# A change to a kernel

A Trainium2 kernel in Tile for eight cores. Each change is traced through the code before it is run; then its result is given, and at the end why.

## The inputs

From the reference program:

~~~python
kernel_name = 'mk_conv_preact_d1_conv_nchw384_r2_1af4f1'
_drawn_inputs = setup_float32
def setup_float32(seed: int=0):
    np.random.seed(seed)
    _w = jnp.asarray
    def _rec_inputs():
        import jax
        import jax.numpy as jnp
        _gk = jax.random.key(0)
        x = -0.0003483 + 1 * jax.random.normal(jax.random.fold_in(_gk, 1), (16, 192, 48, 48), jnp.float32)
        return x
    x = _rec_inputs()
    def _L0_conv_setup():
        import jax, jax.numpy as jnp
        import numpy as np
        EPS = 1e-12
        key = jax.random.key(0)
        k1, k2, k3 = jax.random.split(key, 3)
        b, c, H, W = (16, 192, 48, 48)
        heads = 8
        x = jax.random.normal(k1, (b, c, H, W), dtype=jnp.float32)
        w_qkv = jax.random.normal(k2, (c, 3 * c), dtype=jnp.float32) / np.sqrt(c)
        temperature = jnp.ones((1, heads, 1, 1), dtype=jnp.float32)
        w_out = jax.random.normal(k3, (c, c), dtype=jnp.float32) / np.sqrt(c)
        b_out = jnp.zeros((c,), dtype=jnp.float32)
        return {'x': x, 'w_qkv': w_qkv, 'temperature': temperature, 'w_out': w_out, 'b_out': b_out}
    _L0_conv_all = _L0_conv_setup()
    _L0_conv_in = {k: v for k, v in _L0_conv_all.items() if k in ('w_qkv', 'temperature', 'w_out', 'b_out')}
    del _L0_conv_all
    return {'x': x, 'L0_conv_w_qkv': _L0_conv_in['w_qkv'], 'L0_conv_temperature': _L0_conv_in['temperature'], 'L0_conv_w_out': _L0_conv_in['w_out'], 'L0_conv_b_out': _L0_conv_in['b_out']}
def setup_float32(seed=0):
    import zlib
    import numpy as np
    out = dict(_drawn_inputs(seed))
    spreads = {'L0_conv_temperature': (1.0, 0.2), 'L0_conv_b_out': (0.0, 0.1)}
    factors = {}
    for name, (base, spread) in spreads.items():
        noise = np.random.default_rng([zlib.crc32(name.encode()), seed]).standard_normal(out[name].shape)
        drawn = base * np.exp(spread * noise) if base else spread * noise
        out[name] = jnp.asarray(drawn.astype(out[name].dtype))
    for name, factor in factors.items():
        out[name] = (out[name] * factor).astype(out[name].dtype)
    return out
def setup_inputs():
    return {k: jnp.asarray(v).astype(jnp.bfloat16) for k, v in setup_float32(0).items()}
~~~

## The kernel

This version passes the check below.

~~~python
import numpy as np
import ml_dtypes
from concourse import mybir
from concourse import bass
from concourse.masks import make_identity
from concourse.libnrt import (
    PhysicalAddress,
    get_dma_mask_from_physical,
    logical_to_physical_core_id,
)
BF = mybir.dt.bfloat16
F32 = mybir.dt.float32
ALU = mybir.AluOpType
ACTF = mybir.ActivationFunctionType
ENG = mybir.EngineType
AX = mybir.AxisListType
PSUM = bass.MemoryType.PSUM
NB = 2
N = 2304
CH = 96
NBLK = N // 128
CUTS = ((0, 320, 768, 1280, 1792, N), (0, 448, 1088, 1728, N))
NQ = N // 4
PIECES = ((0, 256), (256, NQ))
STEPS = ((0, 2), (2, 4), (4, 6), (6, 8), (8, 9))
FOUR = ((1,), (4, 5), (2, 3), (6, 7))
THREE = ((1,), (4, 5), (2, 3, 6, 7))
ONE = ((1, 2, 3, 4, 5, 6, 7),)
GROUPS = ((FOUR, FOUR, FOUR, THREE, THREE), (FOUR, THREE, THREE, ONE))
LSC = 2.0**24
BIG = 2.0**46
RMAX = 1e12 / 4096.0
ROWK = float(np.sqrt(N / 72.0))
def input_shard_spec():
    return {"x": (("core_a", "core_b", "hbm"), None, None, None)}
def _senders(arm):
    base = arm.logical - arm.logical % 8
    dst = logical_to_physical_core_id(base, arm.node_id_4)
    masks = {}
    for r in range(1, 8):
        src = logical_to_physical_core_id(base + r, arm.node_id_4)
        masks[r] = get_dma_mask_from_physical(src, dst)
    pa = PhysicalAddress.from_phys(dst, node_id=arm.node_id_4)
    return masks, dict(pid=pa.pnc, routing_id=pa.rid)
def _constants(nc):
    ident = np.eye(CH, dtype=np.float32)
    grp = np.arange(CH) // 6
    same = (grp[:, None] == grp[None, :]).astype(np.float32)
    f32 = np.zeros((128, 4 * CH), np.float32)
    f32[0:CH, 0:CH] = ident
    f32[0:CH, CH : 2 * CH] = same / 6.0
    f32[:, 2 * CH :] = (np.arange(128)[:, None] % 32 == np.arange(192)[None, :] // 6) / 6.0
    hsel = (np.arange(CH)[None, :] // 24 == np.arange(4)[:, None]).astype(np.float32)
    b16 = np.zeros((CH, 3 * CH + 386), np.float32)
    b16[:, 0:CH] = same
    b16[:, CH : 2 * CH] = same - 12.0 * ident
    b16[0, 2 * CH : 3 * CH] = 1.0
    b16[1:5, 2 * CH : 3 * CH] = hsel
    for t in range(2):
        b16[0, (3 + t) * CH : (4 + t) * CH] = -BIG
        b16[1:5, (3 + t) * CH : (4 + t) * CH] = BIG * hsel
    b16[0, 5 * CH :] = 2.0**-87
    bf = lambda a: np.ascontiguousarray(a).astype(ml_dtypes.bfloat16)
    return (
        nc.inline_tensor(np.ascontiguousarray(f32), name="tab_f32"),
        nc.inline_tensor(bf(b16), name="tab_b16"),
    )
def kernel(tc, ins, outs):
    nc = tc.nc
    x, wqkv, temp = ins["x"], ins["L0_conv_w_qkv"], ins["L0_conv_temperature"]
    wout, bout = ins["L0_conv_w_out"], ins["L0_conv_b_out"]
    xv = x.rearrange("b (t p) h w -> b p t (h w)", t=2)
    ov = outs[0].rearrange("(r b) (t p) h w -> b p r t (h w)", b=NB, t=2)
    tab_f, tab_b = _constants(nc)
    with (
        tc.sbuf_pool(name="cst", bufs=1) as cst,
        tc.sbuf_pool(name="big", bufs=1) as big,
        tc.sbuf_pool(name="wk", bufs=1) as wk,
        tc.tile_pool(name="ps", bufs=2, space=PSUM) as ps,
    ):
        recv = []
        for b in range(NB):
            for p in range(len(CUTS[b]) - 1):
                w = CUTS[b][p + 1] - CUTS[b][p]
                recv.append(
                    [big.tile([CH, len(g), 2, w], BF, name=f"recv{b}_{p}_{g[0]}") for g in GROUPS[b][p]]
                )
        flat = [t for row in recv for t in row]
        identb = cst.tile([CH, CH], BF, name="identb")
        make_identity(nc, identb[:])
        xall = [big.tile([CH, 2, N + 2], BF, name=f"x{b}") for b in range(NB)]
        xs = [t[:, :, 2 : N + 2] for t in xall]
        xq = big.tile([128, 6, NQ], BF, name="xq")
        xqv = x[0].rearrange("(c j) h w -> c j (h w)", j=6).rearrange("c j (g n) -> g c j n", g=4)
        for k, (a, e) in enumerate(PIECES):
            for g in range(4):
                (nc.sync, nc.scalar)[g % 2].dma_start(
                    out=xq[32 * g : 32 * (g + 1), :, a:e], in_=xqv[g, :, :, a:e]
                )
        nc.scalar.preload_act_table_set("natural_log_exp_and_others")
        tf = cst.tile([128, 4 * CH], F32, name="tf")
        nc.sync.dma_start(out=tf[:], in_=tab_f[:])
        tb = cst.tile([CH, 3 * CH + 386], BF, name="tb")
        nc.sync.dma_start(out=tb[:], in_=tab_b[:])
        nc.sync.dma_start(out=xs[1][:, :, 0:512], in_=xv[1, :, :, 0:512])
        wsb = cst.tile([CH, 2, 576], BF, name="wsb")
        nc.sync.dma_start(out=wsb[:], in_=wqkv.rearrange("(t p) j -> p t j", t=2))
        tmp = cst.tile([CH, 8], BF, name="tmp")
        bo = cst.tile([1, 192], BF, name="bo")
        with nc.allow_non_contiguous_dma(reason="eight values on every partition"):
            nc.scalar.dma_start(
                out=tmp[:], in_=temp.rearrange("a h c d -> a (h c d)").to_broadcast([CH, 8])
            )
        nc.scalar.dma_start(out=bo[:], in_=bout.rearrange("(a j) -> a j", a=1))
        nc.scalar.dma_start(out=xs[1][:, :, 512:1280], in_=xv[1, :, :, 512:1280])
        nc.sync.dma_start(out=xs[1][:, :, 1280:N], in_=xv[1, :, :, 1280:N])
        for a, e in ((0, 768), (768, N)):
            nc.sync.dma_start(out=xs[0][:, :, a:e], in_=xv[0, :, :, a:e])
        wo = cst.tile([CH, 2, 192], BF, name="wo")
        nc.sync.dma_start(out=wo[:], in_=wout.rearrange("(t p) j -> p t j", t=2))
        identf = tf[0:CH, 0:CH]
        bd = tf[0:CH, CH : 2 * CH]
        sel = tf[:, 2 * CH :]
        rowc = tb[:, 0 : 2 * CH].rearrange("p (k c) -> p k c", k=2)
        warm = cst.tile([128, 256], BF, name="warm")
        nc.vector.memset(warm[:], 0.0)
        xtq = big.tile([128, NBLK // 2, 193, 2], BF, name="xtq")
        nc.vector.memset(xtq[:, :, 192, :], 1.0)
        xt1 = big.tile([128, NBLK, 193], BF, name="xt1")
        xts = [None, xt1]
        ones = cst.tile([CH, CH], BF, name="ones")
        nc.gpsimd.memset(ones[:], 1.0)
        epsc = cst.tile([CH, 2], F32, name="epsc")
        nc.gpsimd.memset(epsc[:], 1e-5)
        res = [
            [
                big.tile([CH, 2, CUTS[b][p + 1] - CUTS[b][p]], BF, name=f"res{b}_{p}")
                for p in range(len(CUTS[b]) - 1)
            ]
            for b in range(NB)
        ]
        wvt = cst.tile([CH, 2, 192], BF, name="wvt")
        wkt = cst.tile([CH, 2, 192], BF, name="wkt")
        for i in range(2):
            nc.gpsimd.tensor_tensor(
                wkt[:, i].rearrange("p (h d) -> p h d", h=8),
                wsb[:, i, 192:384].rearrange("p (h d) -> p h d", h=8),
                tmp[:].rearrange("p (h a) -> p h a", a=1).to_broadcast([CH, 8, 24]),
                ALU.mult,
            )
        ga, gb = [None, None], [None, None]
        class Unit:
            def __init__(self, b, k, m):
                self.b, self.k, self.m = b, k, m
            def tr(self, tag="py"):
                self.pt = ps.tile([128, 2, 2, CH], BF, name="pt", tag=tag, bufs=2)
                for j in range(self.m):
                    for t in range(2):
                        nc.tensor.transpose(
                            self.pt[:, j, t, :],
                            xs[self.b][:, t, (self.k + j) * 128 : (self.k + j + 1) * 128],
                            identb[:],
                        )
            def ev(self, eng):
                dst = xts[self.b][:, self.k : self.k + self.m, 0:192]
                src = self.pt[:, 0 : self.m].rearrange("p m t c -> p m (t c)")
                if eng == "v":
                    nc.vector.tensor_copy(dst, src)
                else:
                    nc.scalar.copy(dst, src)
            def mm(self, lo=0, hi=2):
                b, xt = self.b, xts[self.b]
                if self.k == 0 and lo == 0:
                    ga[b] = ps.tile([CH, 193], F32, name="ga", tag="ga", bufs=1)
                    gb[b] = ps.tile([CH, 193], F32, name="gb", tag="gb", bufs=1)
                for j in range(self.k + lo, self.k + min(hi, self.m)):
                    sp = j == NBLK - 1
                    nc.tensor.matmul(
                        ga[b][:], lhsT=xt[:, j, 0:CH], rhs=xt[:, j], start=j == 0, stop=sp,
                        skip_group_check=True,
                    )
                    nc.tensor.matmul(
                        gb[b][:, CH:193], lhsT=xt[:, j, CH:192], rhs=xt[:, j, CH:193],
                        start=j == 0, stop=sp, skip_group_check=True,
                    )
        units = [[Unit(b, 2 * u, 2) for u in range(NBLK // 2)] for b in range(NB)]
        def dummy(k, w=128):
            wp = ps.tile([128, 256], F32, name="wp", tag="t", bufs=2)
            for _ in range(k):
                nc.tensor.matmul(
                    wp[:, 0:w], lhsT=warm[:, 0:128], rhs=warm[:, 0:w], start=True, stop=True
                )
        def pv_tr():
            pv[0] = ps.tile([CH, 2, 2, CH], BF, name="pv", tag="py", bufs=2)
            for t in range(2):
                for ct in range(2):
                    nc.tensor.transpose(
                        pv[0][:, t, ct, :],
                        wsb[:, ct, 384 + CH * t : 384 + CH * (t + 1)],
                        identb[:],
                    )
        def pv_ev():
            nc.vector.tensor_copy(wvt[:].rearrange("p t (c k) -> p t c k", c=2), pv[0][:])
        pv = [None]
        def chain(b, at):
            a, bb = ga[b], gb[b]
            sb = wk.tile([CH, 2], BF, name="sb")
            mv = wk.tile([CH, 2, 2], F32, name="mv")
            raw = wk.tile([CH, CH], F32, name="raw")
            so = ps.tile([CH, 2, 2], F32, name="so", tag="sm", bufs=2)
            if b == 0:
                for k in (2, 0, 1):
                    for t in range(2):
                        nc.tensor.matmul(
                            so[:, 1, t : t + 1], lhsT=sel[:, CH * t : CH * (t + 1)],
                            rhs=sqa[:, k : k + 1], start=k == 2 and t == 0, stop=False,
                            skip_group_check=True,
                        )
            else:
                nc.tensor.matmul(
                    so[:, 1], lhsT=bd, rhs=epsc[:], start=True, stop=False, skip_group_check=True
                )
            at("pre")
            for dst in (mv[:, 0], sb):
                nc.vector.tensor_scalar(dst[:, 0:1], a[:, 192:193], 1.0 / N, None, ALU.mult)
                nc.vector.tensor_scalar(dst[:, 1:2], bb[:, 192:193], 1.0 / N, None, ALU.mult)
            nc.scalar.copy(raw[:], a[:, CH:192])
            if b == 1:
                junk = wk.tile([CH, CH], BF, name="junk")
                for t, g in enumerate((a[:, 0:CH], bb[:, CH:192])):
                    nc.vector.scalar_tensor_tensor(
                        junk[:], g, 1.0 / N, identf, ALU.mult, ALU.mult,
                        accum_out=mv[:, 1, t : t + 1],
                    )
            rp = ps.tile([1, 2, 2, CH], F32, name="rp", tag="sm", bufs=2)
            for t in range(2):
                nc.tensor.matmul(
                    rp[:, :, t, :], lhsT=sb[:, t : t + 1], rhs=rowc, start=True, stop=True,
                    skip_group_check=True,
                )
            at("rp")
            for k in range(b + 1):
                nc.tensor.matmul(
                    so[:, k], lhsT=bd, rhs=mv[:, k], start=False, stop=k == b,
                    skip_group_check=True,
                )
            nc.tensor.matmul(
                bb[:, 0:CH], lhsT=raw[:], rhs=identf, start=False, stop=False,
                skip_group_check=True,
            )
            at("stats")
            rw = wk.tile([1, 2, 2, CH], BF, name="rw")
            nc.scalar.activation(rw[:], rp[:], ACTF.Copy, scale=ROWK)
            at("so")
            dv = wk.tile([CH, 2], F32, name="dv")
            mq = wk.tile([CH, 2], F32, name="mq")
            for t in range(2):
                nc.vector.tensor_scalar(
                    mq[:, t : t + 1], so[:, 0, t : t + 1], so[:, 0, t : t + 1],
                    so[:, 1, t : t + 1], ALU.mult, ALU.subtract,
                )
            nc.vector.tensor_scalar(xall[b][:, :, 1], so[:, 0, :], -1.0, None, ALU.mult)
            nc.scalar.activation(dv[:], mq[:], ACTF.Ln, scale=-1.0)
            nc.scalar.activation(dv[:], dv[:], ACTF.Exp, scale=-0.5)
            at("var")
            for k in range(2):
                ra, rb = rw[:, k], rw[:, 1 - k]
                nc.tensor.matmul(
                    a[:, 0:192], lhsT=ra[:, 0], rhs=rb.rearrange("p t c -> p (t c)"),
                    start=False, stop=k == 1, skip_group_check=True,
                )
                nc.tensor.matmul(
                    bb[:, 0:192], lhsT=ra[:, 1], rhs=rb.rearrange("p t c -> p (t c)"),
                    start=False, stop=k == 1, skip_group_check=True,
                )
            gs = wk.tile([CH, 2, 192], BF, name="gs")
            nc.vector.tensor_copy(gs[:, 0], a[:, 0:192])
            nc.scalar.copy(gs[:, 1], bb[:, 0:192])
            dw = wk.tile([CH, 2, 384], BF, name="dw")
            dk = wk.tile([CH, 2, 192], BF, name="dk")
            nc.vector.tensor_scalar(dw[:, 0, 192:384], wsb[:, 0, 192:384], dv[:, 0:1], None, ALU.mult)
            nc.scalar.mul(dw[:, 1, 192:384], wsb[:, 1, 192:384], dv[:, 1:2])
            for i in range(2):
                nc.vector.tensor_scalar(
                    dw[:, i, 0:192], wsb[:, i, 0:192], dv[:, i : i + 1], None, ALU.mult
                )
                (nc.vector if b else nc.gpsimd).tensor_scalar(
                    dk[:, i], wkt[:, i], dv[:, i : i + 1], None, ALU.mult
                )
            at("gs")
            tk = ps.tile([CH, 2, 192], F32, name="tk", tag="t", bufs=2)
            tps = [ps.tile([CH, 192], F32, name="tp", tag=g, bufs=2) for g in ("t", "sm")]
            for dst, c in (((tk[:, 0], tk[:, 1]), 192), (tps, 0)):
                for i in range(2):
                    for j in range(2):
                        nc.tensor.matmul(
                            dst[i][:], lhsT=gs[:, j, CH * i : CH * (i + 1)],
                            rhs=dw[:, j, c : c + 192], start=j == 0, stop=j == 1,
                            skip_group_check=True,
                        )
            sp = ps.tile([CH, 386], F32, name="sp", tag="sm", bufs=2)
            nc.tensor.matmul(
                sp[:], lhsT=tb[0:5, 2 * CH : 3 * CH], rhs=tb[0:5, 3 * CH :],
                start=True, stop=False, skip_group_check=True,
            )
            at("T")
            tq = wk.tile([CH, 2, 192], BF, name="tq")
            prk = wk.tile([CH, 2, 192], BF, name="prk")
            prq = wk.tile([CH, 2, 192], BF, name="prq")
            nc.vector.tensor_tensor(prk[:], tk[:], dw[:, :, 192:384], ALU.mult)
            for i in range(2):
                nc.scalar.copy(tq[:, i], tps[i][:])
                nc.vector.tensor_tensor(prq[:, i], tq[:, i], dw[:, i, 0:192], ALU.mult)
            at("pr")
            for i in range(2):
                for t in range(2):
                    nc.tensor.matmul(
                        sp[:, 384 + t : 385 + t],
                        lhsT=prk[:, i, CH * t : CH * (t + 1)], rhs=ones[:, 0:1],
                        start=False, stop=False, skip_group_check=True,
                    )
            for i in range(2):
                for t in range(2):
                    nc.tensor.matmul(
                        sp[:, CH * t : CH * (t + 1)],
                        lhsT=dk[:, i, CH * t : CH * (t + 1)],
                        rhs=tq[:, i, CH * t : CH * (t + 1)],
                        start=False, stop=False, skip_group_check=True,
                    )
            for i in range(2):
                nc.tensor.matmul(
                    sp[:, 192:384], lhsT=ones[:], rhs=prq[:, i],
                    start=False, stop=i == 1, skip_group_check=True,
                )
            at("norm")
            nr = wk.tile([CH, 194], F32, name="nr")
            nc.scalar.activation(nr[:], sp[:, 192:386], ACTF.Ln, scale=LSC)
            nc.scalar.activation(nr[:], nr[:], ACTF.Exp, scale=-0.5)
            nrk = wk.tile([CH, 2], F32, name="nrk")
            lo = wk.tile([CH, 2, CH], F32, name="lo")
            lj = wk.tile([CH, 2, CH], F32, name="lj")
            ng = wk.tile([CH, 2], F32, name="ng")
            ex = wk.tile([CH, 2, CH], BF, name="ex")
            sm = wk.tile([CH, 2], F32, name="smx")
            aa = wk.tile([CH, 2, CH], BF, name="aa")
            at("rn")
            nc.vector.tensor_scalar(nrk[:], nr[:, 192:194], RMAX, -(2.0**24), ALU.min, ALU.mult)
            for t in range(2):
                nc.vector.scalar_tensor_tensor(
                    lo[:, t], nr[:, CH * t : CH * (t + 1)], RMAX, sp[:, CH * t : CH * (t + 1)],
                    ALU.min, ALU.mult,
                )
            for t in range(2):
                nc.vector.tensor_scalar(
                    lj[:, t], lo[:, t], nrk[:, t : t + 1], None, ALU.mult, ALU.min,
                    accum_out=ng[:, t : t + 1],
                )
                nc.scalar.activation(
                    ex[:, t], lj[:, t], ACTF.Exp, scale=-1.0,
                    bias=ng[:, t : t + 1], accum_out=sm[:, t : t + 1],
                )
            at("exp")
            for t in range(2):
                nc.vector.reciprocal(sm[:, t : t + 1], sm[:, t : t + 1])
                nc.vector.tensor_scalar(aa[:, t], ex[:, t], sm[:, t : t + 1], None, ALU.mult)
            at("aa")
            ct = wk.tile([CH, 2, 192], BF, name="ct")
            ms = wk.tile([CH, 2, 192], BF, name="ms", bufs=2)
            cps = [ps.tile([CH, 192], F32, name="cp", tag="sm", bufs=2) for _ in range(2)]
            mps = [ps.tile([CH, 192], F32, name="mp", tag="t", bufs=2) for _ in range(2)]
            for t in range(2):
                nc.tensor.matmul(cps[t][:], lhsT=aa[:, t], rhs=wvt[:, t], start=True, stop=True)
                nc.scalar.copy(ct[:, t], cps[t][:])
            at("ct")
            for t in range(2):
                for i in range(2):
                    nc.tensor.matmul(
                        mps[i][:], lhsT=ct[:, t, CH * i : CH * (i + 1)], rhs=wo[:, t],
                        start=t == 0, stop=t == 1, skip_group_check=True,
                    )
            ys, bp = first(b)
            at("mp")
            nc.vector.tensor_scalar(ms[:, 0], mps[0][:], dv[:, 0:1], None, ALU.mult)
            nc.scalar.mul(ms[:, 1], mps[1][:], dv[:, 1:2])
            at("ms")
            bias = wk.tile([CH, 2], F32, name="bias", bufs=2)
            outp[b] = (ms, bias)
            n, w, lo, hi = span(b, 0, 0)
            for i in range(2):
                nc.tensor.matmul(
                    ys[0][:, 0 : w + 1], lhsT=ms[:, i, 0:CH], rhs=xall[b][:, i, 1 : w + 2],
                    start=False, stop=i == 1, skip_group_check=True,
                )
            for i in range(2):
                nc.tensor.matmul(
                    bp[:], lhsT=ms[:, i, CH:192], rhs=xall[b][:, i, 1:2],
                    start=False, stop=i == 1, skip_group_check=True,
                )
            for i in range(2):
                nc.tensor.matmul(
                    ys[1][:, 0:w], lhsT=ms[:, i, CH:192], rhs=xs[b][:, i, lo:hi],
                    start=False, stop=i == 1, skip_group_check=True,
                )
            nc.scalar.copy(bias[:, 1:2], bp[:])
            dst = res[b][0]
            nc.vector.scalar_tensor_tensor(
                dst[:, 0], ys[0][:, 1 : w + 1], ys[0][:, 0:1], xs[b][:, 0, lo:hi], ALU.add, ALU.add
            )
            nc.scalar.activation(dst[:, 1], ys[1][:, 0:w], ACTF.Identity, bias=bias[:, 1:2])
            nc.vector.tensor_copy(bias[:, 0:1], ys[0][:, 0:1])
            send(b, 0)
        sqa = cst.tile([128, len(PIECES) + 1], F32, name="sqa")
        nc.gpsimd.memset(sqa[:, len(PIECES) :], 1.5e-5)
        sqj = xt1[:].rearrange("p k c -> p (k c)")[:, 0 : 6 * NQ].rearrange("p (j n) -> p j n", j=6)
        def squares(p):
            lo, hi = PIECES[p]
            nc.scalar.activation(
                sqj[:, :, lo:hi], xq[:, :, lo:hi], ACTF.Square,
                scale=float(1.0 / np.sqrt(N)), accum_out=sqa[:, p : p + 1],
            )
        def spin(lo, hi):
            nc.vector.transpose(
                xtq[:].rearrange("p m c a -> p m (c a)")[:, lo:hi, 0:384].bitcast(F32).rearrange(
                    "p m (c j) -> p j m c", j=6
                ),
                xq[:, :, 64 * lo : 64 * hi].bitcast(F32),
            )
        def gram(lo, hi):
            for m in range(lo, hi):
                for k in range(2):
                    e = dict(
                        start=m == 0 and k == 0, stop=m == NBLK // 2 - 1 and k == 1,
                        skip_group_check=True,
                    )
                    nc.tensor.matmul(
                        ga[0][:], lhsT=xtq[:, m, 0:CH, k], rhs=xtq[:, m, :, k], **e
                    )
                    nc.tensor.matmul(
                        gb[0][:, CH:193], lhsT=xtq[:, m, CH:192, k], rhs=xtq[:, m, CH:193, k], **e
                    )
        outp = [None, None]
        def span(b, p, c):
            w = CUTS[b][p + 1] - CUTS[b][p]
            n = -(-w // 512)
            w //= n
            lo = CUTS[b][p] + c * w
            return n, w, lo, lo + w
        def part(b, ys, t, i, p, c):
            n, w, lo, hi = span(b, p, c)
            nc.tensor.matmul(
                ys[t][:, 0:w], lhsT=outp[b][0][:, i, CH * t : CH * (t + 1)],
                rhs=xs[b][:, i, lo:hi], start=i == 0, stop=i == 1,
            )
        def first(b):
            n, w, lo, hi = span(b, 0, 0)
            ys = [
                ps.tile([CH, 512], F32, name="y", tag=("py", "sm")[t], bufs=2) for t in range(2)
            ]
            bp = ps.tile([CH, 1], F32, name="bp", tag="sm", bufs=2)
            nc.tensor.matmul(
                ys[1][:, 0:w], lhsT=identb[:], rhs=xs[b][:, 1, lo:hi], start=True,
                stop=False, skip_group_check=True,
            )
            for t in range(2):
                nc.tensor.matmul(
                    (ys[0][:, 0:1], bp[:])[t], lhsT=bo[:, CH * t : CH * (t + 1)], rhs=ones[0:1, 0:1],
                    start=True, stop=False, skip_group_check=True,
                )
            return ys, bp
        def evac(b, p, c, ys, add, stage=None):
            n, w, lo, hi = span(b, p, c)
            bias = outp[b][1]
            dst = res[b][p][:, :, c * w : (c + 1) * w]
            if stage in (None, 1):
                nc.vector.scalar_tensor_tensor(
                    dst[:, 0], ys[0][:, 0:w], bias[:, 0:1], xs[b][:, 0, lo:hi], ALU.add, ALU.add
                )
            if stage in (None, 2):
                nc.scalar.activation(dst[:, 1], ys[1][:, 0:w], ACTF.Identity, bias=bias[:, 1:2])
            if stage in (None, 3):
                if add:
                    nc.vector.tensor_tensor(dst[:, 1], dst[:, 1], xs[b][:, 1, lo:hi], ALU.add)
                if c == n - 1:
                    send(b, p)
        def apply(b, p, c):
            ys = []
            for t in range(2):
                ys.append(ps.tile([CH, 512], F32, name="y", tag=("py", "t")[t], bufs=2))
                for i in range(2):
                    part(b, ys, t, i, p, c)
            evac(b, p, c, ys, True)
        def rows(ys, b, p, t):
            n, w, lo, hi = span(b, p, 0)
            if t:
                nc.tensor.matmul(
                    ys[1][:, 0:w], lhsT=identb[:], rhs=xs[b][:, 1, lo:hi], start=True, stop=False
                )
            for i in range(2):
                nc.tensor.matmul(
                    ys[t][:, 0:w], lhsT=outp[b][0][:, i, CH * t : CH * (t + 1)],
                    rhs=xs[b][:, i, lo:hi], start=i == 0 and t == 0, stop=i == 1,
                )
        def outs2():
            return [
                ps.tile([CH, 512], F32, name="y", tag=("py", "t")[t], bufs=2) for t in range(2)
            ]
        offs = [0]
        for row in recv:
            offs.append(offs[-1] + len(row))
        def slot(b, p):
            return b * (len(CUTS[0]) - 1) + p
        def send(b, p):
            s = slot(b, p)
            for arm in tc.SwitchCoreId([ENG.Pool], n=256):
                masks, to = _senders(arm)
                r = arm.logical % 8
                if r:
                    g, q = next((k, q) for k, q in enumerate(GROUPS[b][p]) if r in q)
                    cc.remote_dma(
                        recv[s][g][:, q.index(r)], res[b][p][:],
                        remote_sem=cc.sems[offs[s] + g], dma_engine_mask=masks[r], **to,
                    )
                elif s == 0:
                    cc.wait_entry_barrier(synchronizes=[])
        def drain(seq):
            keys = [(int(e[0]), int(e[2]), "OABCD".index(e[1]) - 1) for e in seq.split()]
            for arm in tc.SwitchCoreId([ENG.Pool, ENG.SP], n=256):
                masks, to = _senders(arm)
                if arm.logical % 8 == 0:
                    for b, p, g in keys:
                        s = slot(b, p)
                        lo, hi = CUTS[b][p], CUTS[b][p + 1]
                        if g < 0:
                            nc.sync.dma_start(out=ov[b][:, 0, :, lo:hi], in_=res[b][p][:])
                            continue
                        cc.wait_inc(
                            cc.sems[offs[s] + g],
                            sum(bin(masks[q]).count("1") for q in GROUPS[b][p][g]),
                            acquire=[recv[s][g][:]],
                        )
                        for k, r in enumerate(GROUPS[b][p][g]):
                            nc.sync.dma_start(out=ov[b][:, r, :, lo:hi], in_=recv[s][g][:, k])
        U = units[1]
        hooks0 = {
            "pre": lambda: U[0].tr(),
            "stats": lambda: U[1].tr(),
            "so": lambda: U[0].ev("a"),
            "var": lambda: U[1].ev("v"),
            "gs": lambda: (pv_tr(), dummy(7), pv_ev(), U[2].tr()),
            "T": lambda: U[0].mm(0, 1),
            "pr": lambda: U[2].ev("a"),
            "norm": lambda: (
                U[0].mm(1, 2), U[3].tr("t"), U[4].tr("t"), U[1].mm(), U[5].tr(), U[2].mm(),
                U[3].ev("v"),
            ),
            "rn": lambda: (U[5].ev("a"), U[3].mm(), U[6].tr()),
            "exp": lambda: (U[4].ev("v"), U[4].mm(), U[7].tr(), U[5].mm()),
            "aa": lambda: U[6].ev("v"),
            "ct": lambda: U[8].tr(),
            "mp": lambda: U[7].ev("v"),
            "ms": lambda: U[8].ev("v"),
        }
        late = []
        hooks1 = {
            "pre": lambda: (late.append(outs2()), rows(late[0], 0, 4, 0)),
            "rp": lambda: rows(late[0], 0, 4, 1),
            "so": lambda: evac(0, 4, 0, late[0], False),
            "gs": lambda: dummy(8),
            "T": lambda: dummy(8),
            "exp": lambda: dummy(16),
        }
        with tc.collective(
            replica_groups=[list(range(8))], shared_outs=[t[:] for t in flat],
            sems=offs[-1],
        ) as cc:
            with tc.manual_schedule(engines={ENG.PE, ENG.DVE, ENG.Activation, ENG.Pool, ENG.SP}):
                dummy(14, 256)
                ga[0] = ps.tile([CH, 193], F32, name="ga", tag="ga", bufs=1)
                gb[0] = ps.tile([CH, 193], F32, name="gb", tag="gb", bufs=1)
                for p in range(2):
                    squares(p)
                nc.gpsimd.memset(xt1[:, :, 192:193], 1.0)
                for lo, hi in STEPS:
                    spin(lo, hi)
                    gram(lo, hi)
                chain(0, lambda k: hooks0.get(k, lambda: None)())
                apply(0, 1, 0)
                apply(0, 2, 0)
                for u in U[6:]:
                    u.mm()
                drain("0O0 0A0 0O1 0B0 0C0 0A1 0D0 0O2 0B1 0A2 0C1 0D1 0B2 0C2 0D2")
                ys = outs2()
                for t in range(2):
                    rows(ys, 0, 3, t)
                evac(0, 3, 0, ys, False)
                chain(1, lambda k: hooks1.get(k, lambda: None)())
                drain("0O3 0A3 0B3 0O4 0A4 0C3 0B4 1O0 1A0 0C4 1B0 1C0 1D0")
                for p in range(1, len(CUTS[1]) - 1):
                    apply(1, p, 0)
                    apply(1, p, 1)
                    drain(("1O1 1A1 1B1 1C1", "1O2 1A2 1B2 1C2", "1O3 1A3")[p - 1])
~~~

## The check

Each version is built for the chip and then run in the instruction-level simulator with its race detector on. The run must end, and the outputs must be finite and agree with the reference within bounds. A version can fail by a data race, a semaphore race, a deadlock, NaN or inf, wrong values, a read of memory that it has not written, or a refusal by the build. The simulator fills memory that was never written with NaN and refuses most reads of bytes that still belong to an earlier tile. Tile gives a tile its slot at its first write; tiles of one tag take their slots in the order in which the code first writes them, while other ready work may be reordered; a deadlock over slots is found when the kernel is built. The race detector takes semaphore waits and drains, with what follows from them, as order. Queue order serves between TensorE's matmuls and transposes, except in the row-tile case below; on another engine it does not order a compute instruction's write after an earlier compute instruction's read, whatever the distance. It also counts as data races, when nothing orders them, two engines on one PSUM bank and 32-partition quadrant, reads included; two matmuls from different row tiles of one tiling mode into one bank and quadrant; and two Pool instructions in which different Q7 cores both read or both write the same 16 partitions, the cores being counted from each operand's start partition. A wait on an engine's compute instruction covers its earlier compute instructions. Most reads of SBUF or PSUM bytes last written under another tensor's name are refused, padding included.

## Change 1, to the kernel above

~~~diff
--- before.py
+++ after.py
@@ -93,10 +93,9 @@
         xq = big.tile([128, 6, NQ], BF, name="xq")
         xqv = x[0].rearrange("(c j) h w -> c j (h w)", j=6).rearrange("c j (g n) -> g c j n", g=4)
         for k, (a, e) in enumerate(PIECES):
-            for g in range(4):
-                (nc.sync, nc.scalar)[g % 2].dma_start(
-                    out=xq[32 * g : 32 * (g + 1), :, a:e], in_=xqv[g, :, :, a:e]
-                )
+            (nc.sync, nc.scalar)[k].dma_start(
+                out=xq[:, :, a:e].rearrange("(g c) j n -> g c j n", g=4), in_=xqv[:, :, :, a:e]
+            )
         nc.scalar.preload_act_table_set("natural_log_exp_and_others")
         tf = cst.tile([128, 4 * CH], F32, name="tf")
         nc.sync.dma_start(out=tf[:], in_=tab_f[:])
~~~

### Trace

1. The diff has one hunk. The eight loads of `xq` (two pieces times four groups, alternating `nc.sync` and `nc.scalar`) become two: k=0 on sync for columns 0:256, k=1 on scalar for 256:576. The destination becomes `xq[:, :, a:e].rearrange("(g c) j n -> g c j n", g=4)` and the source `xqv[:, :, :, a:e]`. No PSUM bank, pool tag, tile shape or written semaphore is altered.

2. Do the two sides agree in shape? `xqv` is `g c j n` with g=4, c=192/6=32, j=6, n=2304/4=576. The destination splits 128 into 4×32, keeping j and n. For k=0 both are [4,32,6,256], for k=1 [4,32,6,320]. The logical pairing also matches the old code: group g, channel c goes to partition 32g+c. Nothing is lost at the level of names and counts.

3. What are the steps of the destination? A row of `xq` is 6·576 = 3456 elements, or 6912 bytes. The view has dim 0 = g with a step of 32 rows (count 4), dim 1 = c with a step of one row (count 32), then j with step 576 and n with step 1. The old slice `xq[32 * g : 32 * (g + 1), :, a:e]` had the partition in dim 0 with a step of one row. Now a later dim, c, steps whole partitions.

4. Is that legal for a DMA? The Trainium skill's page DMA: Bandwidth & Descriptors states that an SBUF-side pattern whose non-leading dim steps whole partitions builds and runs but mis-addresses: the partition is taken from dim 0 only, and later steps run inside that partition's row. Both copies are plain direct DMAs from sync and scalar, and no shape register appears, so the exempt case is not the printed one.

5. Run by hand for k=0. g=0, c=0 lands at partition 0, offset 0: right. g=0, c=1 should reach partition 1; by that rule it goes to partition 0, 6912 bytes further. The middle trip g=2, c=16 goes to partition 64, 110,592 bytes on. The last, g=3, c=31, goes to partition 96, 214,272 bytes on, and its last j run ends 5·1152+512 = 6272 bytes later, at 220,544. Only partitions 0, 32, 64 and 96 are touched.

6. Can that stay inside memory? A partition has 224 KiB active, 229,376 bytes. The `recv` tiles alone hold 7·2·2304·2 bytes for each of two batches, 129,024 bytes, beside `xall` and the rest. Unless `xq` starts within about 8.8 KB of offset 0, the walk leaves the partition; where it does not, it covers other tiles.

7. Could the view be folded back? The destination steps 32·row and row fold into one dim [row,128], which would put every element right. The source steps are g=576 and c=6·2304=13824, which do not fold, so matching dims between the sides would keep the split. Whether the builder folds each side by itself is not in the printed lines; this is what leaves room for a pass. A refusal of the four-dim pattern is likewise open: the Trainium skill does not say that it is refused.

8. Who reads `xq`? `squares(0)` reads `xq[:, :, 0:256]` on all 128 partitions, and `spin(0, 2)` reads `xq[:, :, 0:128]` likewise. No other line writes `xq`. Under step 4, partitions 1 to 31, 33 to 63 and so on hold nothing written. Those are reads of unwritten memory, if the stray write has not already been stopped as out of bounds.

9. Ordering and waits: each piece is now written by one DMA instead of four. `squares(0)` needs only k=0 and `squares(1)` only k=1; `spin(4, 6)` reads columns 256:384 of k=1. These dependencies go through the tile accesses, and no manual wait belonged to the removed loop. No ordering fault arises from the count of DMAs. The slowest dim of 4 also confines each copy to at most 4 engines, which costs time only.

10. Weighing: sizes and intended mapping close, ordering closes, and the partition step in dim 1 does not. The fault first met is the load itself running past its partition, or, if that is let through, `squares(0)` reading partitions that were never written. Next in likelihood come a refusal at build over the same operand, and a pass if the two partition dims are folded into one. The forecast is an out-of-bounds access or unwritten read.

Verdict before the run: it reads memory that it has not written, or goes out of bounds (chance of passing: 27 in 100).

### Result

The version read memory that it had not written, or went out of bounds.

~~~text
concourse.bass_interp.WorkerFailure: Worker process crashed during simulation: 1 (exit code 1), 2 (exit code 1), 3 (exit code 1), 4 (exit code 1), 5 (exit code 1), 6 (exit code 1), 7 (exit code 1), 8 (exit code 1)
Worker 1 raised ValueError: xq_142: access pattern [[110592, 4], [576, 192], [1, 256]] at element offset 0, with 2-byte elements, spans bytes [0, 220544) of each partition, counted from the tensor's first byte there, but the tensor's bytes there are [0, 6912). On trn2 a run past the end does not wrap into the next partition: it lands on whatever is allocated after the tensor in the same one. Keep the access inside the tensor, or allocate one tensor that covers the whole range
(The other workers' errors are in this exception's `raised`, and on stderr.)
~~~

## Why change 1 failed

Another version passed the same check. Against the failing version:

~~~diff
--- before.py
+++ after.py
@@ -94,7 +94,7 @@
         xqv = x[0].rearrange("(c j) h w -> c j (h w)", j=6).rearrange("c j (g n) -> g c j n", g=4)
         for k, (a, e) in enumerate(PIECES):
             (nc.sync, nc.scalar)[k].dma_start(
-                out=xq[:, :, a:e].rearrange("(g c) j n -> g c j n", g=4), in_=xqv[:, :, :, a:e]
+                out=xq[:, :, a:e], in_=xqv[:, :, :, a:e]
             )
         nc.scalar.preload_act_table_set("natural_log_exp_and_others")
         tf = cst.tile([128, 4 * CH], F32, name="tf")
~~~

The changed load takes its destination as `xq[:, :, a:e].rearrange("(g c) j n -> g c j n", g=4)`. That puts g in dim 0 with a step of 32 rows and leaves the channel c, which steps whole partitions, in a later dim. The message shows the result: `[[110592, 4], [576, 192], [1, 256]]`. 110592 is 32·3456 elements. The c and j dims have become one run of 192 steps of 576, since 6·576 = 3456 is exactly one row.

The later dims are taken inside one partition: 191·576 + 256 = 110,272 elements, or 220,544 bytes, against the 6912 bytes of an `xq` row. So the access is refused at the first copy, k=0.

The deciding rule is in the message and also on the Trainium skill's DMA page: the partition comes from dim 0 alone, and later steps run inside that partition's row.

The repair's `out=xq[:, :, a:e]` keeps the 128 partitions in dim 0. The source still walks g then c, the same order as partition 32g+c, so the right elements land. This is a cure, not a silencing of the check. A chip would be harmed: the page says such a DMA builds and runs but puts data in unrelated SBUF bytes.

The trace in hindsight. Steps 3 to 5 decided it. The numbers of step 5 hold: 16·6912 = 110,592, 31·6912 = 214,272, and 214,272 + 6272 = 220,544, the end that the message gives. Step 10 is off in one point: it has the load stopped for running past its partition, while the bound that refused it is the end of the tensor's own 6912 bytes there, so the place of `xq` that step 6 weighs did not matter. The result settles step 7's doubts: the builder did not fold g and c on the destination, though it did fold c and j, and it did not refuse the pattern. The unwritten reads of step 8 were not reached.

To carry over. When several per-group DMAs into SBUF are merged into one, check that the SBUF side keeps every partition in dim 0 and that only the DRAM side is split into groups.
